# Start-up work moved between queues: metadata loads onto the SP queue behind the keys, and the zeroing of the odd half of agg split between VectorE and ScalarE

A Trainium2 kernel in raw Bass, reviewed for correctness before it was run.

## The reference

~~~python
import numpy as np
import jax
import jax.numpy as jnp
def _softmax(x, axis=-1):
    return jax.nn.softmax(x, axis=axis)
def _gelu(x):
    return jax.nn.gelu(x, approximate=True)
def _silu(x):
    return jax.nn.silu(x)
def _sigmoid(x):
    return jax.nn.sigmoid(x)
def _layernorm(x, axis=-1, eps=1e-05):
    m = jnp.mean(x, axis=axis, keepdims=True)
    v = jnp.var(x, axis=axis, keepdims=True)
    return (x - m) / jnp.sqrt(v + eps)
def _scatter_add(tgt, idx, src, axis=0):
    return tgt.at[idx].add(src)
def _segment_sum(src, seg, n):
    return jax.ops.segment_sum(src, seg, n)
kernel_name = 'mk_gnn_preln_d1_gnn_r8_fca230'
def setup_inputs(seed: int=0):
    np.random.seed(seed)
    _w = jnp.asarray
    def _rec_inputs():
        import jax
        import jax.numpy as jnp
        _gk = jax.random.key(seed)
        x = -0.000202 + 1 * jax.random.normal(jax.random.fold_in(_gk, 1), (6250, 64), jnp.float32)
        _s = jax.random.randint(jax.random.fold_in(_gk, 2), (100000,), 0, 6250, jnp.int32)
        _d = jax.random.randint(jax.random.fold_in(_gk, 3), (100000,), 0, 6250, jnp.int32)
        _loop = jnp.arange(6250, dtype=jnp.int32)
        src = jnp.concatenate([_s, _d, _loop])
        dst = jnp.concatenate([_d, _s, _loop])
        _o = jnp.argsort(dst, stable=True)
        src = src[_o]
        dst = dst[_o]
        edge_attr_64 = -5.16925e-05 + 1.00005 * jax.random.normal(jax.random.fold_in(_gk, 11), (206250, 64), jnp.float32)
        return (x, src, dst, edge_attr_64)
    x, src, dst, edge_attr_64 = _rec_inputs()
    def _L0_gnn_setup():
        import jax, jax.numpy as jnp
        import numpy as np
        N_NODES = 12500
        N_EDGES = 200000
        D = 64
        key = jax.random.key(seed)
        ks = jax.random.split(key, 7)
        x = jax.random.normal(ks[0], (N_NODES, D), dtype=jnp.float32)
        edge_index = jax.random.randint(ks[1], (2, N_EDGES), 0, N_NODES, dtype=jnp.int64)
        edge_attr = jax.random.normal(ks[2], (N_EDGES, D), dtype=jnp.float32)
        s = 1.0 / np.sqrt(D)
        W1 = jax.random.normal(ks[3], (D, D), dtype=jnp.float32) * s
        b1 = jnp.zeros((D,), dtype=jnp.float32)
        W2 = jax.random.normal(ks[4], (D, D), dtype=jnp.float32) * s
        b2 = jnp.zeros((D,), dtype=jnp.float32)
        return {'x': x, 'edge_index': edge_index, 'edge_attr': edge_attr, 'W1': W1, 'b1': b1, 'W2': W2, 'b2': b2}
    _L0_gnn_all = _L0_gnn_setup()
    _L0_gnn_in = {k: v for k, v in _L0_gnn_all.items() if k in ('W1', 'b1', 'W2', 'b2')}
    del _L0_gnn_all
    return {'x': x, 'src': src, 'dst': dst, 'edge_attr_64': edge_attr_64, 'L0_gnn_W1': _L0_gnn_in['W1'], 'L0_gnn_b1': _L0_gnn_in['b1'], 'L0_gnn_W2': _L0_gnn_in['W2'], 'L0_gnn_b2': _L0_gnn_in['b2']}
def reference(x, src, dst, edge_attr_64, L0_gnn_W1, L0_gnn_b1, L0_gnn_W2, L0_gnn_b2):
    import jax
    import jax.numpy as jnp
    def _L0_gnn_ref(x, edge_index, edge_attr, W1, b1, W2, b2):
        import jax, jax.numpy as jnp
        import numpy as np
        N_NODES = 12500
        N_EDGES = 200000
        D = 64
        src = edge_index[0]
        dst = edge_index[1]
        msg = jax.nn.relu(x[src] + edge_attr)
        agg = jax.ops.segment_sum(msg, dst, num_segments=x.shape[0])
        h = x + agg
        h = jax.nn.relu(h @ W1 + b1)
        return h @ W2 + b2
    edge_index = jnp.stack([src, dst])
    h = jnp.maximum(_layernorm(x, axis=-1), 0.0)
    x = x + _L0_gnn_ref(h, edge_index, edge_attr_64, L0_gnn_W1, L0_gnn_b1, L0_gnn_W2, L0_gnn_b2)
    return x
_drawn_inputs = setup_inputs
def setup_inputs(seed=0):
    import zlib
    import numpy as np
    out = dict(_drawn_inputs(seed))
    spreads = {'L0_gnn_b1': (0.0, 0.8), 'L0_gnn_b2': (0.0, 0.8)}
    factors = {}
    for name, (base, spread) in spreads.items():
        noise = np.random.default_rng([zlib.crc32(name.encode()), seed]).standard_normal(out[name].shape)
        drawn = base * np.exp(spread * noise) if base else spread * noise
        out[name] = jnp.asarray(drawn.astype(out[name].dtype))
    for name, factor in factors.items():
        out[name] = (out[name] * factor).astype(out[name].dtype)
    return out
~~~

## The kernel before

This version passed the check below.

Parts that the change does not touch are left out, as marked.

~~~python
from contextlib import ExitStack
import numpy as np
import concourse.bass as bass
from concourse import mybir
from concourse.alu_op_type import AluOpType as ALU
ACT = mybir.ActivationFunctionType
F32 = mybir.dt.float32
I32 = mybir.dt.int32
U8 = mybir.dt.uint8
AX_X = mybir.AxisListType.X
P = 128
D = 64
EPS = 1e-5
ROW_BYTES = 4 * D
N_NODES = 6250
N_EDGES = 206250
NODES_PER_PART = -(-N_NODES // P)
NODES_PAD = NODES_PER_PART * P
GROUP = 7
N_GROUPS = NODES_PER_PART // GROUP
assert N_GROUPS * GROUP == NODES_PER_PART
TILES_PER_CHUNK = 13
CHUNK = TILES_PER_CHUNK * P
N_CHUNKS = -(-N_EDGES // CHUNK)
EDGES_PAD = N_CHUNKS * CHUNK
SLOTS = 4
PAIR = 2
PAIRS = SLOTS // PAIR
TURNS = N_CHUNKS // SLOTS
assert TURNS * SLOTS == N_CHUNKS
MARGIN = 8
WIN = 64
AGG_COLS = MARGIN + NODES_PAD + WIN
BLOCK = 64
ENDS = 2
SEGMENT_STEPS = 3
N_BLOCKS = NODES_PAD // BLOCK
BANK = 512
TURN_ROWS = (4, GROUP - 4)
TURNS_BESIDE = ((0, 1), (2, 3), (4, 5), (6,))
FIRST_HALF = 4
NEAR_CHUNKS, FAR_CHUNKS = slice(0, 3 * SLOTS), slice(3 * SLOTS, N_CHUNKS)
PART = 192
FIRST_PART_TURN = 2
LOOP_PARTS = TURNS - FIRST_PART_TURN
LOOP_NODES = LOOP_PARTS * PART
LAST_NODES = 6048
END_PARTS = ((LOOP_NODES, LAST_NODES), (LAST_NODES, NODES_PAD))
END_COLS = NODES_PAD - LOOP_NODES
PENULT, LAST = LOOP_PARTS, LOOP_PARTS + 1
N_PARTS = LOOP_PARTS + len(END_PARTS)
PARTS = [(k * PART, (k + 1) * PART) for k in range(LOOP_PARTS)] + list(END_PARTS)
LAST_CHUNK = -(-LAST_NODES * N_EDGES // (N_NODES * CHUNK)) + 1
assert LOOP_NODES < LAST_NODES and N_CHUNKS - SLOTS < LAST_CHUNK < N_CHUNKS
WEIGHT_LOADS = 9
PE_MAX = 4
END_LATE = 3
END_EARLY = TILES_PER_CHUNK - END_LATE
CHUNKS_FREE = 2
CANDS_FREE = CHUNKS_FREE * PE_MAX
CAND = GROUP
ROWS_AT = (28, 16)
ROWS_A_LOAD = 16
ROW_TILES = (TURNS - 1) * PAIRS * sum(ROWS_AT) // P
def row_chunk(k):
    half = -(-P * (k + 1) // sum(ROWS_AT)) - 1
    return half // PAIRS + 1, half % PAIRS * PAIR + (k + 1) % PAIR
ROW_CHUNKS = [row_chunk(k) for k in range(ROW_TILES)]
PE_SPARED = ROW_CHUNKS[2::5]
assert (TURNS - 1, SLOTS - 1) not in ROW_CHUNKS and len(set(ROW_CHUNKS)) == ROW_TILES
assert len(PE_SPARED) % PE_MAX == 0
KEY_BLOCKS = N_GROUPS
KEYS_BEHIND = 1
POOL_LOW = 3
NEAR_GROUPS = sum(len(g) for g in TURNS_BESIDE[:3])
PAIRED = -(-GROUP // 2)
WAKES = 8
KEYS_AFTER = 3
DVE_ZEROS = 3000
CAND_BANKS = 4
F16 = mybir.dt.float16
BF16 = mybir.dt.bfloat16
SCALE = 2048.0
assert D ** 0.5 * SCALE < 65504
ROUND = 1.5 * 2.0 ** 23
def pe_tiles(t, u):
    return PE_MAX - int((t, u) in PE_SPARED) if (t, u) != (0, 0) else 0
def row_tiles(t, u):
    return int((t, u) in ROW_CHUNKS)
def pool_tiles(t, u):
    return TILES_PER_CHUNK - pe_tiles(t, u) - row_tiles(t, u)
def pe_before(t, u, i=0):
    return sum(pe_tiles(c // SLOTS, c % SLOTS) for c in range(t * SLOTS + u)) + i
def pool_through(t, u):
    return sum(pool_tiles(k, u) for k in range(t + 1))
def rows_through(t, u):
    return P * (sum(k <= t for k, slot in ROW_CHUNKS if slot == u))
def row_before(k):
    t, u = ROW_CHUNKS[k]
    before = [turn for turn, slot in ROW_CHUNKS[:k] if slot == u]
    return before[-1] * SLOTS + u if before else None
def cand_bank(t, u, i):
    return pe_before(t, u, i) % CAND_BANKS
def bank_uses_before(t, u, i):
    before = pe_before(t, u, i)
    return before - CAND_BANKS + 1 if before >= CAND_BANKS else None
def row_share(t, h, edges):
    begin = ((t - 1) * PAIRS + h) * sum(ROWS_AT) + (ROWS_AT[0] if edges else 0)
    return range(begin, min(begin + ROWS_AT[edges], P * ROW_TILES))
def x_piece(g):
    return slice(g * PAIRED * P, (g + 1) * PAIRED * P)
def build(nc, x_nodes, x_cols, x_t, src_t, src_rows, src_keys, src_cands, dst_t, base_t, edges_t, w1, b1, w2, b2, out):
    h_table = nc.dram_tensor("h_table", [NODES_PAD, D], F32, kind="Internal").ap()
    h_bytes = h_table.rearrange("n d -> (n d)").bitcast(U8)
    h_store = h_table.rearrange("(a p b) d -> p a (b d)", a=N_GROUPS, p=P)
    key_table = nc.dram_tensor("key_table", [P, P * PE_MAX], F16, kind="Internal").ap()
    with ExitStack() as ctx:
        def sb(name, shape, dt=F32):
            return ctx.enter_context(nc.sbuf_tensor(name, shape, dt))
        def sem(name):
            return ctx.enter_context(nc.semaphore(name))
# ... lines 122 to 150 left out
        iota_p = sb("iota_p", [P, 1], I32)
        iota_f = sb("iota_f", [P, P])
        iota_pf = sb("iota_pf", [P, 1])
        ident = sb("ident", [P, P])
        ones_col = sb("ones_col", [P, 1])
        dst_i = sb("dst_i", [P, N_CHUNKS, TILES_PER_CHUNK], I32)
        base_i = sb("base_i", [P, N_CHUNKS], I32)
        base_f = sb("base_f", [P, N_CHUNKS])
        side = sb("side", [P, N_CHUNKS, ENDS, TILES_PER_CHUNK])
# ... lines 160 to 184 left out
        row_pick = sb("row_pick", [P, PAIR, P], F16)
        src_c = sb("src_c", [P, N_CHUNKS, PE_MAX], I32)
        cand_mask = sb("cand_mask", [P, N_CHUNKS * PE_MAX, CAND])
        key_iota_i = sb("key_iota_i", [P, KEY_BLOCKS], I32)
# ... lines 189 to 201 left out
        picked = [sb(f"picked{i}", [P, D, CAND]) for i in range(PE_MAX)]
        agg = sb("agg", [2 * D, AGG_COLS])
        w1_sb = sb("w1_sb", [2 * D, D])
        w2_sb = sb("w2_sb", [2 * D, D])
# ... lines 206 to 214 left out
        ps_edge = ctx.enter_context(nc.psum_tensor("ps_edge", [P, 2 * BANK], F32))
        ps = [ctx.enter_context(nc.psum_tensor(f"ps{i}", [P, BANK], F32)) for i in range(2)] + \
            [ps_edge[:, i * BANK:(i + 1) * BANK] for i in range(2)]
        edge_near = ps_edge[:, 0:TILES_PER_CHUNK * D].rearrange("p (r d) -> p r d", d=D)
        ps_cand = [ctx.enter_context(nc.psum_tensor(f"ps_cand{i}", [P, BANK], F32)) for i in range(CAND_BANKS)]
# ... lines 220 to 222 left out
        x_loaded = [sem(f"x_loaded{g}") for g in range(N_GROUPS)]
        meta_loaded = sem("meta_loaded")
        keys_loaded = sem("keys_loaded")
        near_centred = sem("near_centred")
        near_squared = sem("near_squared")
# ... lines 228 to 233 left out
        store_begun = sem("store_begun")
        part_ends_made = sem("part_ends_made")
        weights_loaded = sem("weights_loaded")
        consts_made = sem("consts_made")
        iota_made = sem("iota_made")
        odd_half_zeroed = sem("odd_half_zeroed")
        ident_made = sem("ident_made")
        dve_step = sem("dve_step")
        centred = sem("centred")
# ... lines 243 to 308 left out
        def gather_rows(rows, idx, tiles, signal, released=None):
            for r in range(tiles):
                if released is not None and r in released:
                    nc.gpsimd.wait_ge(cands_ready, released[r])
                nc.gpsimd.indirect_dma_start(
                    out=rows[:, r, :], out_offset=None, in_=h_table,
                    in_offset=bass.IndirectOffsetOnAxis(ap=idx[:, r:r + 1], axis=0),
# ... lines 316 to 323 left out
        def iota_grid(n):
            return iota_f[:, 0:n].unsqueeze(1).to_broadcast([P, TILES_PER_CHUNK, n])
        def alone(t, u):
            return isinstance(t, int) and (t, u) == (TURNS - 1, SLOTS - 1)
# ... lines 328 to 344 left out
        def first_layer(nodes, n, out, done):
            layer_of(agg[:, MARGIN + nodes:MARGIN + nodes + n], n, out, done)
        def layer_of(nodes, n, out, done):
            for half in range(2):
                last = nc.tensor.matmul(out[half * D:(half + 1) * D, :], w1_sb[:, :],
                                        nodes[:, half * (n // 2):(half + 1) * (n // 2)], start=True, stop=True)
            last.then_inc(done, 1)
        def first_relu(out, bank, ready):
            nc.scalar.activation(out, bank, ACT.Relu, bias=b1_sb[:, 0:1]).then_inc(ready, 1)
        def second_layer(z1, out, done):
            for half in range(2):
                rows = slice(half * D, (half + 1) * D)
                last = nc.tensor.matmul(out[rows, :], w2_sb[rows, :], z1[rows, :], start=True, stop=True)
            last.then_inc(done, 1)
        def add_residual(out, x, bank, ready):
            nc.vector.scalar_tensor_tensor(out=out, in0=bank, scalar=b2_sb[:, 0:1], in1=x, op0=ALU.add,
                                           op1=ALU.add).then_inc(ready, 1)
        part_bank = [ps[1][:, k * (PART // 2):(k + 1) * (PART // 2)] for k in range(2)]
        def end_cols(part):
            start, stop = END_PARTS[part - LOOP_PARTS]
            return slice((start - LOOP_NODES) // 2, (stop - LOOP_NODES) // 2)
        def end_bank(part, layer):
            start, stop = END_PARTS[part - LOOP_PARTS]
            return ps_cand[2 * (part - LOOP_PARTS) + layer][:, 0:(stop - start) // 2]
        def first_end_layer(part, done):
            first_layer(END_PARTS[part - LOOP_PARTS][0], END_PARTS[part - LOOP_PARTS][1] - END_PARTS[part - LOOP_PARTS][0],
                        end_bank(part, 0), done)
        block = ctx.enter_context(nc.Block())
        @block.sync
        def _(sp):
            sp.dma_start(x_c[:, x_piece(1)], x_cols[:, x_piece(1)]).then_inc(x_loaded[1], 16)
            sp.dma_start(idx_all[:, 0:SLOTS, :], src_t[:, 0:SLOTS, :]).then_inc(first_idx_loaded, 16)
            for g in range(3, N_GROUPS, 2):
                sp.dma_start(x_c[:, x_piece(g)], x_cols[:, x_piece(g)]).then_inc(x_loaded[g], 16)
            sp.dma_start(src_k[:, :], src_keys).then_inc(keys_loaded, 16)
            for h in range(PAIRS):
                sp.dma_start(edge_pair[h][:, :, :, :], edges_t[:, h * PAIR:(h + 1) * PAIR, :, :]
                             ).then_inc(edge_loaded[h], 16)
            for g in range(N_GROUPS):
                sp.wait_ge(h_ready, g + 1)
                sp.dma_start(h_store[:, g, :], h_a[:, group_rows(g), :].rearrange("p b d -> p (b d)")
                             ).then_inc(h_stored, 16)
            sp.wait_ge(keys_made, 1)
            sp.dma_start(key_table, key_h[:, :]).then_inc(keys_stored, 16)
            sp.wait_ge(keys_stored, 16)
            for h in range(1, PAIRS):
                sp.dma_start(key_pair[h][:, :, :].rearrange("p c e -> p (c e)"),
                             key_table[h * PAIR:(h + 1) * PAIR].rearrange("c e -> (c e)").partition_broadcast(P)
                             ).then_inc(key_loaded[h], 16)
            def fetch_rows(rows):
                while len(rows):
                    k, p = rows.start // P, rows.start % P
                    n = min(ROWS_A_LOAD, len(rows), P - p)
                    if p == 0 and row_before(k) is not None:
                        sp.wait_ge(summed, row_before(k) + 1 + SLOTS)
                    _, places = nc.values_load_multi_w_load_instructions(
                        row_at[k:k + 1, p:p + n], engines=(mybir.EngineType.SP,), min_val=0,
                        max_val=(NODES_PAD - 1) * ROW_BYTES,
                        skip_runtime_bounds_check_because="the sources are node numbers")
                    for i, place in enumerate(places):
                        sp.dma_start(gath_bytes[ROW_CHUNKS[k][1]][p + i:p + i + 1, 0:ROW_BYTES],
                                     h_bytes[bass.ds(place, ROW_BYTES)].unsqueeze(0)
                                     ).then_inc(rows_landed[ROW_CHUNKS[k][1]], 16)
                    rows = rows[n:]
            def load_pair(t, h):
                rows = bass.ds(t * SLOTS + h * PAIR, PAIR)
# ... lines 411 to 414 left out
                sp.dma_start(key_pair[h][:, :, :].rearrange("p c e -> p (c e)"),
                             key_table[rows].rearrange("c e -> (c e)").partition_broadcast(P)
                             ).then_inc(key_loaded[h], 16)
                fetch_rows(row_share(t, h, False))
# ... lines 419 to 455 left out
            sp.wait_ge(flag_ready, 1)
            flag = sp.value_load(outside_i[0:1, 0:1], min_val=0, max_val=P)
            with sp.If(flag > 0):
                with sp.Fori(0, N_CHUNKS) as c:
                    sp.wait_ge(g_free, c + 1)
                    sp.dma_start(idx_again[:, :].rearrange("p (c r) -> p c r", c=1), src_t[:, bass.ds(c, 1), :]
                                 ).then_inc(g_idx_loaded, 16)
                    sp.dma_start(edge_pair[0][:, 0:1, :, :], edges_t[:, bass.ds(c, 1), :, :]).then_inc(g_edge_loaded, 16)
                sp.wait_ge(out_stored, 16 * N_PARTS)
                with sp.Fori(0, LOOP_PARTS) as k:
                    sp.dma_start(part_x[:, :], x_t[:, bass.ds(k * (PART // 2), PART // 2)]).then_inc(again_loaded, 16)
                    sp.wait_ge(again_out, k + 1)
                    sp.sem_inc(store_begun, 1)
                    sp.dma_start(out[:, bass.ds(k * (PART // 2), PART // 2)], part_out[:, :]).then_inc(again_stored, 16)
                    sp.wait_ge(again_stored, k * 16 + 16)
                    sp.sem_inc(store_begun, 1)
                store_end(PENULT, again_out, PENULT + 1, again_stored)
                store_end(LAST, again_out, LAST + 1, again_stored)
                sp.wait_ge(again_stored, 16 * N_PARTS)
            sp.wait_ge(out_stored, 16 * N_PARTS)
        @block.gpsimd
        def _(pool):
            nc.gpsimd.iota(iota_i[:, :], [[1, P]], base=0, channel_multiplier=0).then_inc(iota_made, 1)
            nc.gpsimd.iota(iota_p[:, :], [[0, 1]], base=0, channel_multiplier=1).then_inc(iota_made, 1)
            nc.gpsimd.iota(key_iota_i[:, :], [[P, KEY_BLOCKS]], base=0, channel_multiplier=1).then_inc(iota_made, 1)
            part_ends = part_ends_i[:, :].rearrange("p (t u) -> p t u", u=SLOTS)
            nc.gpsimd.iota(part_ends[:, :, 0:1], [[PART, TURNS], [0, 1]], base=-PART, channel_multiplier=0
                           ).then_inc(part_ends_made, 1)
            nc.gpsimd.iota(part_ends[:, :, 1:SLOTS], [[PART, TURNS], [0, SLOTS - 1]], base=0, channel_multiplier=0
                           ).then_inc(part_ends_made, 1)
            pool.wait_ge(part_ends_made, 2)
            nc.gpsimd.memset(agg[D:2 * D, DVE_ZEROS:], 0.0).then_inc(odd_half_zeroed, 1)
            def gather_first():
                for r in range(TILES_PER_CHUNK):
                    nc.gpsimd.indirect_dma_start(
                        out=slot_rows(0, 0)[:, r, :], out_offset=None, in_=x_nodes,
                        in_offset=bass.IndirectOffsetOnAxis(ap=idx_all[:, 0, r:r + 1], axis=0),
                    ).then_inc(gathered[0], 16)
            def gather_chunk(t, u):
                if (t, u) == (1, 0):
                    pool.wait_ge(late_idx_loaded, 16)
                pool.wait_ge(summed, t * SLOTS + (u + 1))
                n, m, k = pool_tiles(t, u), pe_tiles(t, u), row_tiles(t, u)
                released = {i * n // m: pe_before(t, u, i) + 1 for i in range(m)}
                if not alone(t, u):
                    gather_rows(slot_rows(t, u)[:, k:, :], idx_all[:, t * SLOTS + u, k:], n, gathered[u], released)
                    return
                early = n - END_LATE
                gather_rows(slot_rows(t, u)[:, m:, :], idx_all[:, t * SLOTS + u, m:], early, gathered[u],
                            {r: count for r, count in released.items() if r < early})
                gather_rows(slot_rows(t, u)[:, END_EARLY:, :], idx_all[:, t * SLOTS + u, END_EARLY:], END_LATE, gathered_late,
                            {r - early: count for r, count in released.items() if r >= early})
            pool.sem_inc(summed, SLOTS)
            pool.sem_inc(cands_ready, CANDS_FREE)
            pool.wait_ge(first_idx_loaded, 16)
            gather_first()
            pool.wait_ge(h_stored, 16 * N_GROUPS)
            for t in range(TURNS):
                for u in range(SLOTS):
                    if (t, u) != (0, 0):
                        gather_chunk(t, u)
            pool.wait_ge(flag_ready, 1)
            flag = pool.value_load(outside_i[0:1, 0:1], min_val=0, max_val=P)
            with pool.If(flag > 0):
                with pool.Fori(0, N_CHUNKS) as c:
                    pool.wait_ge(g_free, c + 1)
                    pool.wait_ge(g_idx_loaded, c * 16 + 16)
                    pool.sem_inc(slot_taken, 1)
                    gather_rows(gath[0], idx_again, TILES_PER_CHUNK, g_gathered)
        @block.scalar
        def _(act):
            for g in range(0, N_GROUPS, 2):
                act.dma_start(x_c[:, x_piece(g)], x_cols[:, x_piece(g)]).then_inc(x_loaded[g], 16)
            act.dma_start(dst_i[:, :, :], dst_t).then_inc(meta_loaded, 16)
            act.dma_start(base_i[:, :], base_t.partition_broadcast(P)).then_inc(meta_loaded, 16)
            act.dma_start(src_c[:, :, :], src_cands).then_inc(meta_loaded, 16)
            act.wait_ge(consts_made, 1)
            nc.scalar.activation(root_seen[:, :], eps_col[:, :], ACT.Sqrt)
            def square(g):
                act.wait_ge(centred, g + 1)
                nc.scalar.activation(x_sq[:, group_rows(g), :], group_bank[g], ACT.Square
                                     ).then_inc(squared, 1)
            def deviation(groups):
                j = slice(groups[0] * GROUP, (groups[-1] + 1) * GROUP)
                act.wait_ge(summed_sq, groups[-1] + 1)
                nc.scalar.activation(row_std[:, j], row_ssq[:, j], ACT.Sqrt, bias=eps_col[:, 0:1],
                                     scale=1.0 / D).then_inc(std_ready, 1)
            for g in range(FIRST_HALF + 1):
                square(g)
            deviation(range(FIRST_HALF))
            for g in range(FIRST_HALF + 1, N_GROUPS):
                square(g)
            deviation(range(FIRST_HALF, N_GROUPS))
            def spread_keys():
                act.wait_ge(keys_spread, 1)
                nc.scalar.activation(key[1], keys_bank[:, 0:P * PE_MAX], ACT.Copy).then_inc(key_loaded[0], 16)
            for g in range(N_GROUPS):
                act.wait_ge(h_ready, g + 1)
                nc.scalar.activation(table_hi[:, g, :, :], h_a[:, group_rows(g), :].rearrange("p b d -> p d b"),
                                     ACT.Copy, scale=SCALE).then_inc(table_hi_made, 1)
                if g == KEYS_BEHIND:
                    spread_keys()
            agg_rows = agg[0:D, MARGIN:MARGIN + NODES_PAD].rearrange("d (a p b) -> d a b p", a=N_GROUPS, b=GROUP)
            def copy_turned(g):
                for k, n in enumerate(TURN_ROWS):
                    b = sum(TURN_ROWS[:k])
                    act.wait_ge(turned, g * len(TURN_ROWS) + k + 1)
                    nc.scalar.activation(agg_rows[:, g, b:b + n, :],
                                         ps[turn_bank(g, k)][0:D, 0:n * P].rearrange("d (b p) -> d b p", p=P),
                                         ACT.Copy).then_inc(turned_copied, 1)
            def copy_edges(t, u):
                if u % PAIR == 0 or first(t):
                    act.wait_ge(edge_loaded[u // PAIR], t * 16 + 16)
                nc.scalar.activation(edge_near, edge[u], ACT.Copy).then_inc(edge_copied, 1)
            def key_differences(t, u):
                n = pe_tiles(t, u) * P
                if u % PAIR == 0 or first(t):
                    act.wait_ge(key_loaded[u // PAIR], t * 16 + 16)
                if u >= 2 or not first(t):
                    act.wait_ge(cands_ready, pe_before(*back(t, u, 1)) + CANDS_FREE)
                for a in range(KEY_BLOCKS):
                    last = nc.scalar.activation(keyhot[u % 2][:, a, 0:n], key[u][:, P * PE_MAX - n:], ACT.Abs,
                                                bias=key_bias[:, a:a + 1])
                last.then_inc(key_distances, 1)
            def key_hots(t, u):
                n = pe_tiles(t, u) * P
                act.wait_ge(key_distances, t * SLOTS + u - 1)
                nc.scalar.activation(keyhot[u % 2][:, :, 0:n], keyhot[u % 2][:, :, 0:n], ACT.Relu,
                                     bias=hot_bias[:, 0:1], scale=-1.0 / SCALE).then_inc(act_hots, 1)
            def compare_keys(t, u):
                key_differences(t, u)
# ... lines 587 to 593 left out
            def near_deviation():
                act.wait_ge(near_summed, 1)
                nc.scalar.activation(near_std[:, :], near_ssq[:, :], ACT.Sqrt, bias=eps_col[:, 0:1], scale=1.0 / D
                                     ).then_inc(near_std_ready, 1)
            act.sem_inc(act_hots, 2)
# ... lines 599 to 647 left out
        def _(dve):
# ... lines 649 to 660 left out
            nc.vector.tensor_copy(iota_pf[:, :], iota_p[:, :])
            then(nc.vector.tensor_copy(iota_f[:, :], iota_i[:, :]))
            nc.vector.tensor_scalar(ident[:, :], iota_f[:, :], iota_pf[:, 0:1], None,
                                    ALU.is_equal).then_inc(ident_made, 1)
            dve.wait_ge(ident_made, 1)
            for half in (slice(0, D), slice(D, 2 * D)):
                nc.vector.memset(centring[half, D - half.start:2 * D - half.start], 0.0).then_inc(centring_made, 1)
                nc.vector.tensor_scalar(centring[half, half], ident[half, half], -1.0 / D, None, ALU.add
                                        ).then_inc(centring_made, 1)
            nc.vector.tensor_scalar(row_pick[:, 1, :], iota_pf[:, 0:1].to_broadcast([P, P]), 1.0, None, ALU.is_equal
                                    ).then_inc(row_picked, 1)
            nc.vector.memset(agg[D:2 * D, 0:DVE_ZEROS], 0.0).then_inc(odd_half_zeroed, 1)
            def quotient(out, steps_of, n):
                then(nc.vector.tensor_scalar(steps_of[0], n, 1.0 / CAND, -(CAND // 2) / CAND, ALU.mult, ALU.add))
# ... lines 675 to 690 left out
            def scaled(g):
                nc.vector.scalar_tensor_tensor(
                    out=h_a[:, group_rows(g), :], in0=group_bank[g], scalar=0.0,
                    in1=row_rstd[:, group_rows(g)].unsqueeze(2).to_broadcast([P, GROUP, D]),
                    op0=ALU.max, op1=ALU.mult).then_inc(h_ready, 1)
            for g in range(FIRST_HALF + 1):
                if g == KEYS_AFTER:
                    dve.wait_ge(keys_loaded, 16)
                    quotient(key_h[:, :], quot_k, src_k[:, :]).then_inc(keys_made, 1)
                square_sums(g)
# ... lines 701 to 717 left out
            def candidate_masks(t):
                n = SLOTS * PE_MAX
                return nc.vector.tensor_tensor(cand_mask[:, bass.ds(t * n, n), :],
                                               cand[:, bass.ds(t * SLOTS, SLOTS), :].rearrange("p c r -> p (c r)").unsqueeze(2)
                                               .to_broadcast([P, n, CAND]),
                                               iota_f[:, 0:CAND].unsqueeze(1).to_broadcast([P, n, CAND]),
                                               ALU.is_equal).then_inc(masks_made, 1)
            def candidate_numbers():
                then(nc.vector.tensor_copy(src_cf[:, :, :], src_c[:, :, :]))
                then(quotient(quot_c0[:, :, :], (quot_c0[:, :, :], quot_c1[:, :, :]), src_cf[:, :, :]))
                then(nc.vector.scalar_tensor_tensor(out=cand[:, :, :], in0=quot_c0[:, :, :], scalar=-float(CAND),
                                                    in1=src_cf[:, :, :], op0=ALU.mult, op1=ALU.add))
            def sides(chunks, k):
                r = k * (TILES_PER_CHUNK - 1)
                then(nc.vector.tensor_tensor(side[:, chunks, k, :], dst_i[:, chunks, :], dst_i[:, chunks, r:r + 1]
                                             .to_broadcast([P, chunks.stop - chunks.start, TILES_PER_CHUNK]),
                                             ALU.is_equal))
            def window_places(chunks):
                then(nc.vector.tensor_tensor(offset[:, chunks, :], dst_i[:, chunks, 0:TILES_PER_CHUNK:TILES_PER_CHUNK - 1],
                                             base_i[:, chunks].unsqueeze(2)
                                             .to_broadcast([P, chunks.stop - chunks.start, ENDS]), ALU.subtract))
                nc.vector.tensor_copy(place[:, chunks, 0], offset[:, chunks, 0])
                then(nc.vector.scalar_tensor_tensor(out=place[:, chunks, 1], in0=side[:, chunks, 0, TILES_PER_CHUNK - 1],
# ... lines 741 to 745 left out
            def outside_edges():
                then(nc.vector.tensor_reduce(place_max[:, :], place[:, :, :], mybir.AxisListType.XY, ALU.max))
                then(nc.vector.tensor_reduce(place_min[:, :], place[:, :, :], mybir.AxisListType.XY, ALU.min))
                then(nc.vector.tensor_copy(base_f[:, :], base_i[:, :]))
                dve.wait_ge(part_ends_made, 2)
                then(nc.vector.tensor_tensor(room[:, :], base_i[:, :], part_ends_i[:, :], ALU.subtract))
                then(nc.vector.tensor_reduce(least_room[:, :], room[:, :], AX_X, ALU.min))
                then(nc.vector.tensor_reduce(last_base[:, :], base_f[:, LAST_CHUNK:], AX_X, ALU.min))
# ... lines 754 to 769 left out
            def mask_candidates(t, u, i):
# ... lines 771 to 773 left out
                nc.vector.tensor_tensor(picked[i][:, :, :],
                                        ps_cand[cand_bank(t, u, i)][:, 0:D * CAND].rearrange("p (d b) -> p d b", b=CAND),
                                        mask.to_broadcast([P, D, CAND]), ALU.mult).then_inc(masked, 1)
            def add_candidates(t, u, i):
                column = i if alone(t, u) else TILES_PER_CHUNK - pe_tiles(t, u) + i
                dve.wait_ge(masked, pe_before(t, u, i) + 1)
                nc.vector.tensor_reduce(slot_rows(t, u)[:, column, :], picked[i][:, :, :], AX_X, ALU.add).then_inc(selected, 1)
            def window_onehot(t, u):
                c = t * SLOTS + u
                if u % 2 and not first(t):
                    dve.wait_ge(scattered, c - SLOTS + 1)
                nc.vector.tensor_tensor(onehot[u][:, :, :], iota_f[:, 0:WIN].unsqueeze(1).to_broadcast([P, ENDS, WIN]),
                                        place[:, bass.ds(c, 1), :].rearrange("p c k -> p (c k)").unsqueeze(2)
                                        .to_broadcast([P, ENDS, WIN]),
                                        ALU.is_equal)
            def combine(t, u, between=None, ready=None):
# ... lines 790 to 813 left out
            def part_edges(t, u):
                dve.wait_ge(summed, t * SLOTS + (u + 1 + SLOTS))
                for k in range(ENDS):
                    last = nc.vector.scalar_tensor_tensor(
                        out=parts[:, k, :, :], in0=(edge_near if near(t, u) else edge_sum).rearrange("p r d -> p d r"),
                        scalar=0.0,
                        in1=side[:, bass.ds(t * SLOTS + u, 1), k, :].rearrange("p c r -> p (c r)").unsqueeze(1)
                        .to_broadcast([P, D, TILES_PER_CHUNK]), op0=ALU.max, op1=ALU.mult)
                last.then_inc(parted, 1)
            def add_parts(t, u):
# ... lines 824 to 844 left out
            def end_products(c, cols, summed_through):
# ... lines 846 to 850 left out
                for k in range(ENDS):
                    last = nc.vector.scalar_tensor_tensor(
                        out=rows_of[:, k, cols, :], in0=edge_near[:, cols, :], scalar=0.0,
                        in1=side[:, c, k, cols].unsqueeze(2).to_broadcast([P, cols.stop - cols.start, D]),
                        op0=ALU.max, op1=ALU.mult)
                last.then_inc(parted, 1)
            def window_base(t, u):
                return dve.value_load(base_i[0:1, bass.ds(t * SLOTS + u, 1)], min_val=0, max_val=N_NODES - 1)
            def accumulate(t, u, base=None, scattered_through=0, behind=False):
                if base is None:
# ... lines 861 to 864 left out
                window = bass.ds(base + MARGIN, WIN)
                nc.vector.tensor_tensor(agg[:, window], agg[:, window],
                                        scatter_window(t, u), ALU.add).then_inc(accumulated, 1)
            def chunk(t, u, since=2, between=None, late=(6, 5)):
# ... lines 869 to 875 left out
            def near_centre():
# ... lines 877 to 879 left out
                nc.vector.tensor_tensor(slot_rows(0, 0), slot_rows(0, 0),
                                        near_mean[:, :].unsqueeze(2).to_broadcast([P, TILES_PER_CHUNK, D]),
                                        ALU.subtract).then_inc(near_centred, 1)
            def near_square_sums():
                dve.wait_ge(near_squared, 1)
                nc.vector.tensor_reduce(near_ssq[:, :], msg, AX_X, ALU.add).then_inc(near_summed, 1)
            def near_scaled():
                dve.wait_ge(near_std_ready, 1)
                then(nc.vector.reciprocal(near_rstd[:, :], near_std[:, :]))
                then(nc.vector.scalar_tensor_tensor(
                    out=slot_rows(0, 0), in0=slot_rows(0, 0), scalar=0.0,
                    in1=near_rstd[:, :].unsqueeze(2).to_broadcast([P, TILES_PER_CHUNK, D]), op0=ALU.max, op1=ALU.mult))
            near_centre()
            dve.wait_ge(meta_loaded, 16 * 3)
            candidate_numbers()
            candidate_masks(0)
# ... lines 896 to 912 left out
            chunk(1, 0)
            dve.wait_ge(odd_half_zeroed, 2)
            nc.vector.memset(agg[0:D, 0:MARGIN], 0.0)
            dve.wait_ge(turned_copied, N_GROUPS * len(TURN_ROWS))
            nc.vector.memset(agg[0:D, MARGIN + NODES_PAD:], 0.0).then_inc(accumulated, 1)
            for u in range(SLOTS):
                if u > 0:
# ... lines 920 to 964 left out
            with dve.If(flag > 0):
# ... lines 966 to 971 left out
                for k, seen in enumerate((stray, stray_lo)):
                    nc.vector.tensor_tensor(seen[:, :, :], side[:, :, k, :], offset[:, :, k].unsqueeze(2)
                                            .to_broadcast([P, N_CHUNKS, TILES_PER_CHUNK]), ALU.mult).then_inc(g_step, 1)
                dve.wait_ge(g_step, 4)
                nc.vector.tensor_tensor(stray_lo[:, :, :], stray[:, :, :], stray_lo[:, :, :], ALU.max).then_inc(g_step, 1)
                dve.wait_ge(g_step, 5)
                nc.vector.scalar_tensor_tensor(out=stray_lo[:, :, :], in0=dst_i[:, :, :], scalar=1.0,
                                               in1=stray_lo[:, :, :], op0=ALU.add, op1=ALU.mult).then_inc(g_step, 1)
                dve.wait_ge(g_step, 6)
                nc.vector.tensor_tensor(stray[:, :, :], dst_i[:, :, :], stray_lo[:, :, :], ALU.subtract).then_inc(g_step, 1)
                dve.wait_ge(g_step, 7)
                nc.vector.memset(stray_lo[:, 0, 0:1], 0.0).then_inc(g_free, 1)
                with dve.Fori(0, N_CHUNKS) as c:
# ... lines 985 to 992 left out
                    with dve.Fori(0, N_BLOCKS) as b:
                        done = c * N_BLOCKS + b
                        dve.wait_ge(g_step, done + c + 8)
                        nc.vector.tensor_tensor(stray_hot, iota_grid(BLOCK),
                                                stray_rel[:, :].unsqueeze(2).to_broadcast([P, TILES_PER_CHUNK, BLOCK]),
                                                ALU.is_equal).then_inc(g_onehot, 1)
                        dve.wait_ge(g_onehot, done + 1)
# ... lines 1000 to 1002 left out
                        block = bass.ds(b * BLOCK + MARGIN, BLOCK)
                        nc.vector.tensor_tensor(agg[:, block], agg[:, block], ps[0][:, 0:BLOCK], ALU.add).then_inc(g_accumulated, 1)
                        dve.wait_ge(g_accumulated, done + 1)
                with dve.Fori(0, LOOP_PARTS) as k:
                    nc.vector.tensor_copy(again_nodes, agg[:, bass.ds(k * PART + MARGIN, PART)]).then_inc(again_copied, 1)
                    dve.wait_ge(again_layer2, k + 1)
                    dve.wait_ge(again_loaded, k * 16 + 16)
# ... lines 1010 to 1160 left out
def kernel(x, src, dst, edge_attr_64, L0_gnn_W1, L0_gnn_b1, L0_gnn_W2, L0_gnn_b2):
# ... lines 1162 to 1179 left out
    arrays = {
# ... lines 1181 to 1185 left out
        "src_keys": src_keys,
        "src_cands": src_pe.transpose(2, 0, 1),
        "dst_t": dst.reshape(N_CHUNKS, P, TILES_PER_CHUNK).transpose(1, 0, 2),
        "base_t": dst[::CHUNK],
        "edges_t": edges.reshape(N_CHUNKS, P, TILES_PER_CHUNK, D).transpose(1, 0, 2, 3),
        "w1": np.asarray(L0_gnn_W1),
# ... lines 1192 to 1197 left out
    args = [nc.dram_tensor(name, a.shape, mybir.dt.from_np(a.dtype), kind="ExternalInput").ap()
            for name, a in arrays.items()]
    args.append(nc.dram_tensor("out", [2 * D, NODES_PAD // 2], F32, kind="ExternalOutput").ap())
# ... lines 1201 to 1206 left out
~~~

## The change

The change rebalances the start of the kernel. The loads of `src_c`, `dst_i` and `base_i` leave the ScalarE queue and go out from SP once the source keys have landed, so that they do not compete with the node features and keys that are needed first. GpSimd no longer clears part of `agg`, so it can begin its first gathers at once. VectorE clears 4500 columns of the odd half instead of 3000, and ScalarE clears the rest after its last square, with a zero-scaled Copy of a broadcast column.

~~~diff
--- before.py
+++ after.py
@@ -75,9 +75,9 @@
 NEAR_GROUPS = sum(len(g) for g in TURNS_BESIDE[:3])
 PAIRED = -(-GROUP // 2)
 WAKES = 8
 KEYS_AFTER = 3
-DVE_ZEROS = 3000
+DVE_ZEROS = 4500
 CAND_BANKS = 4
 F16 = mybir.dt.float16
 BF16 = mybir.dt.bfloat16
 SCALE = 2048.0
@@ -376,8 +376,12 @@
             sp.dma_start(idx_all[:, 0:SLOTS, :], src_t[:, 0:SLOTS, :]).then_inc(first_idx_loaded, 16)
             for g in range(3, N_GROUPS, 2):
                 sp.dma_start(x_c[:, x_piece(g)], x_cols[:, x_piece(g)]).then_inc(x_loaded[g], 16)
             sp.dma_start(src_k[:, :], src_keys).then_inc(keys_loaded, 16)
+            sp.wait_ge(keys_loaded, 16)
+            sp.dma_start(src_c[:, :, :], src_cands).then_inc(meta_loaded, 16)
+            sp.dma_start(dst_i[:, :, :], dst_t).then_inc(meta_loaded, 16)
+            sp.dma_start(base_i[:, :], base_t.partition_broadcast(P)).then_inc(meta_loaded, 16)
             for h in range(PAIRS):
                 sp.dma_start(edge_pair[h][:, :, :, :], edges_t[:, h * PAIR:(h + 1) * PAIR, :, :]
                              ).then_inc(edge_loaded[h], 16)
             for g in range(N_GROUPS):
@@ -482,10 +486,8 @@
             nc.gpsimd.iota(part_ends[:, :, 0:1], [[PART, TURNS], [0, 1]], base=-PART, channel_multiplier=0
                            ).then_inc(part_ends_made, 1)
             nc.gpsimd.iota(part_ends[:, :, 1:SLOTS], [[PART, TURNS], [0, SLOTS - 1]], base=0, channel_multiplier=0
                            ).then_inc(part_ends_made, 1)
-            pool.wait_ge(part_ends_made, 2)
-            nc.gpsimd.memset(agg[D:2 * D, DVE_ZEROS:], 0.0).then_inc(odd_half_zeroed, 1)
             def gather_first():
                 for r in range(TILES_PER_CHUNK):
                     nc.gpsimd.indirect_dma_start(
                         out=slot_rows(0, 0)[:, r, :], out_offset=None, in_=x_nodes,
@@ -525,11 +527,8 @@
         @block.scalar
         def _(act):
             for g in range(0, N_GROUPS, 2):
                 act.dma_start(x_c[:, x_piece(g)], x_cols[:, x_piece(g)]).then_inc(x_loaded[g], 16)
-            act.dma_start(dst_i[:, :, :], dst_t).then_inc(meta_loaded, 16)
-            act.dma_start(base_i[:, :], base_t.partition_broadcast(P)).then_inc(meta_loaded, 16)
-            act.dma_start(src_c[:, :, :], src_cands).then_inc(meta_loaded, 16)
             act.wait_ge(consts_made, 1)
             nc.scalar.activation(root_seen[:, :], eps_col[:, :], ACT.Sqrt)
             def square(g):
                 act.wait_ge(centred, g + 1)
@@ -544,8 +543,11 @@
                 square(g)
             deviation(range(FIRST_HALF))
             for g in range(FIRST_HALF + 1, N_GROUPS):
                 square(g)
+            act.wait_ge(ident_made, 1)
+            nc.scalar.activation(agg[D:2 * D, DVE_ZEROS:], iota_f[D:2 * D, 0:1].to_broadcast([D, AGG_COLS - DVE_ZEROS]),
+                                 ACT.Copy, scale=0.0).then_inc(odd_half_zeroed, 1)
             deviation(range(FIRST_HALF, N_GROUPS))
             def spread_keys():
                 act.wait_ge(keys_spread, 1)
                 nc.scalar.activation(key[1], keys_bank[:, 0:P * PE_MAX], ACT.Copy).then_inc(key_loaded[0], 16)
~~~

## The check

The check is the build for the chip, then a run in the instruction-level simulator with its race detector on. The run must end, and the outputs must be finite and agree with the reference within bounds. The ways it can end:

A. it passes
B. a data race: two accesses to the same memory (SBUF, PSUM or DRAM) that nothing orders, a PSUM bank conflict among them
C. a semaphore race: a wait that different increments can meet, or an increment or clear that is not ordered with a wait and can change what the wait sees
D. deadlock or hang: instructions wait on each other for ever, whether the build finds the cycle, the simulator stops, or the run times out
E. NaN or inf turns up in an output or on the way
F. wrong values: finite, but they differ from the reference by more than the check allows
G. a read of memory that was never written or still holds another tile's data, or an access out of bounds
H. the build refuses the kernel: no space, an operand or instruction that the hardware rules do not allow, or a check of the builder such as low-precision accumulation
I. the chip stops the program with an error

## The review, before the run

**Zeroing of `agg[D:2*D, :]`.** `AGG_COLS` is 8 + 6272 + 64 = 6344. VectorE writes columns 0 to 4499 (`agg[D:2 * D, 0:DVE_ZEROS]`) and ScalarE writes 4500 to 6343, which is 1844 columns. The ranges share one constant, so they meet without gap or overlap. The even half, which `copy_turned` and two VectorE memsets write, lies on partitions 0 to 63 and is untouched.

The first use of the odd half is the `accumulate` read-modify-write. It comes after `dve.wait_ge(odd_half_zeroed, 2)`. Exactly two increments exist, one from the VectorE memset and one now from ScalarE in place of GpSimd. The wait equals the total, so no single increment can satisfy it early. `first_layer` reads `agg` only once accumulation has taken place.

**The input of the ScalarE Copy.** It reads `iota_f[D:2*D, 0:1]`. VectorE writes `iota_f` under `then(...)`, then reads it to make `ident`, and that instruction increments `ident_made`. ScalarE runs `act.wait_ge(ident_made, 1)` first, so the read follows the write through that chain. No shown line writes `iota_f` again.

Column 0 of the iota is 0 because the pattern is `[[1, P]]` with base 0 and `channel_multiplier=0`. The result is therefore 0 whatever the scale, and no NaN can enter. Input and output are both [64, 1844] fp32 and start at partition 64. A zero-step broadcast is an ordinary free-dimension pattern, and Copy with a scale is already used for `table_hi`.

**Deadlock through ScalarE.** The new instruction stands after `square(6)` and before the second `deviation`. It waits only on `ident_made`, which VectorE raises early without needing ScalarE. VectorE asks for `odd_half_zeroed` only after `chunk(1, 0)`, long after it has supplied what the squares need. A cycle would need some engine to wait for the zeroing before producing something that ScalarE waits for ahead of the Copy, such as `centred` or `summed_sq`, and no such wait is shown.

**Metadata loads.** Three DMAs still add 16 each to `meta_loaded`, and the shown wait is `dve.wait_ge(meta_loaded, 16 * 3)`. Only the full count passes it, so the changed issue order and unordered completion do not matter. The readers are `candidate_numbers`, `sides`, `window_places`, `outside_edges`, `window_base` and the `dve.If(flag > 0)` block; the first is called directly after that wait, and the others run on the same engine. The destinations are separate SBUF tensors. SP and ScalarE both use hardware descriptor generation, and SP already issues `partition_broadcast` loads.

**SP's new wait.** `sp.wait_ge(keys_loaded, 16)` waits for a DMA that SP has just issued and that depends on nothing. VectorE waits on the same value, and neither wait consumes it. Edge loads and later stores start later but keep their semaphores.

**Removed GpSimd wait.** `pool.wait_ge(part_ends_made, 2)` is gone. GpSimd never reads `part_ends_i`. Its consumer is `room` in `outside_edges`, which has its own `dve.wait_ge(part_ends_made, 2)`. The gathers depend on `first_idx_loaded`, `late_idx_loaded`, `h_stored`, `summed` and `cands_ready`, and those in the `pool.If(flag > 0)` block also on `flag_ready`, `g_free` and `g_idx_loaded`, none of which used the removed wait. The initial `sem_inc` calls on `summed` and `cands_ready` stay in the same program order relative to the gathers.

**Other checks.** No PSUM tensor is touched by the new code, so no bank conflict is added. There is no new SBUF allocation. The 4500-column memset and the 1844-column Copy are within instruction size limits. Copy needs no special table. The arithmetic of the result is unchanged.

**Least trusted place.** The removed GpSimd wait deserves the least trust, because a left-out line could rely on it indirectly. An iota consumer that leaned on the old memset's increment would be such a case. The shown consumer has its own wait, and the only shown wait on `odd_half_zeroed` comes late in VectorE's stream. The hidden TensorE block is the second doubt, should it wait on the zeroing early.

Chances: A 0.93, B 0.025, C 0.01, D 0.012, E 0.003, F 0.005, G 0.005, H 0.008, I 0.002.

Forecast: A

## The result

The version passed the check. It also gave the right result on a Trainium2 chip.

## Which parts matter

Each of these was run through the same check:

- the change without its part at lines 380 to 380 (from `for h in range(PAIRS):`) of the kernel before: deadlocked ("DeadlockException: Deadlock detected! / simulate(): machine quiescent with 57 timeline(s) still parked — deadlock: /   core 0 I-12468: parked on SemWait { wait: SyncWait { sync_type: semaphore, id: 111, ant_name: Some("near_summed"), wait_mode: sem_ge_imm, wait_value: Some(1), wait_reg: None }, receive_overhead_ns: 8 }")
- the change without its part at lines 486 to 487 (from `pool.wait_ge(part_ends_made, 2)`) of the kernel before: failed with a data race ("RaceCondition: Single-core race (core 0) / WRITE(agg) without proper synchronization with prior op WRITE(agg) which is Pool instruction #11, but this WRITE is only synchronized with Pool instructions through #8. / Prior Instruction I-8409 :  PL Memset wait:S[part_ends_made]>=2 out=[dt.float32@agg_set+410516:[[6344, 64], [1, 1844]]] mode=Const constant=0  update:S[odd_half_zeroed]++1")
- the change without its part at lines 529 to 531 (from `act.dma_start(dst_i[:, :, :], dst_t).then_inc(meta_loaded, 16)`) of the kernel before: failed with a data race ("RaceCondition: Single-core race (core 0) / WRITE(src_c) without proper synchronization with prior op WRITE(src_c) that updates meta_loaded to 48, but this WRITE only waited on meta_loaded >= 0. Both are SDMA packets (numbered per (queue, engine) ring, over the whole run, in the order their producers registered them): prior is packets on HWDGE queue of Activation (qActDynamicHW) engines 0,1,2,3,4,5,6,7,8,9,10,11,12,13,14,15 (#6 on engine 0); current is packets on HWDGE queue of SP (qSPDynamicHW) engines 0,1,2,3,4,5,6,7,8,9,10,11,12,13,14,15 (#5 on engine ")

## Why

The change moves four pieces of start-up work between engines. It passes because each moved writer was deleted at its old place and added once at its new one, so both semaphore totals and the whole cleared range stay the same, and the waits shown order the new places.

**`meta_loaded`.** Three loads add 16 each, now all from SP, and the vector engine runs `dve.wait_ge(meta_loaded, 16 * 3)`. The wait equals the full total of 48, so neither issue order nor completion order matters.

Two partial runs test both sides of this move:
- With the SP lines left out, no line shown raises `meta_loaded`. In vector code, `near_centre()` comes first, then the wait for 48. The call of `near_square_sums` must come later, because only `near_scaled`'s definition and `near_centre()` stand between its definition and that wait. ScalarE is the waiter in `near_deviation`, at `act.wait_ge(near_summed, 1)`. The vector engine is the holder, stopped before it can raise `near_summed`. The tool reports a park on `near_summed` >= 1.
- With the old ScalarE loads kept, the race detector reports two writes of `src_c`, one from the Activation queue and one from the SP queue. The message says the later write "only waited on meta_loaded >= 0". The total would also have been 96, so a mix of loads could have met 48.

**The odd half of `agg`.** `AGG_COLS` is 8 + 6272 + 64 = 6344. VectorE clears columns 0 to 4499 and ScalarE clears 4500 to 6343, which is 1844 columns. Both bounds use `DVE_ZEROS`, so the ranges meet and do not overlap. `dve.wait_ge(odd_half_zeroed, 2)` needs both increments, and exactly two exist.

Keeping the GpSimd memset fails with a race on `agg`. The prior write is the Pool memset with pattern `[1, 1844]`, which is the range the ScalarE Copy now writes. The printed text does not name the later instruction, but that Copy fits: its one new wait is `ident_made`, and that chain reaches only GpSimd's earlier iotas. With a third increment the count of 2 could also be met before one of the three writes had finished, so a late write of zeros could wipe sums already accumulated (not run).

**The zeros themselves.** The Copy reads column 0 of `iota_f` on partitions 64 to 127. That column is 0 from an iota with `base=0` and `channel_multiplier=0`. `act.wait_ge(ident_made, 1)` orders the read, because the VectorE instruction that raises `ident_made` itself reads the finished `iota_f`. Without that wait, the squares before the Copy may already order the read, since `centring` is made from `ident` and `centred` seems to follow from it; the TensorE lines are left out, so this is not settled (not run). With a source that could hold NaN or inf, `scale=0.0` would not give 0 (not run).

**Added and removed waits.** `sp.wait_ge(keys_loaded, 16)` follows the load that raises it in the same SP stream, so it cannot block for ever. The dropped `pool.wait_ge(part_ends_made, 2)` protected no GpSimd read in the lines shown, and `outside_edges` keeps its own wait before it reads `part_ends_i`.

**Not settled.** No run left out only the ScalarE Copy. By count, `odd_half_zeroed` would stop at 1 and the vector engine would hang at 2 (not run). No run kept `DVE_ZEROS` at 3000 with the rest of the change. The ranges would still meet, so only the balance of work should differ (not run). Nothing shown says how much time the change saves.

## On a chip

The result states that this version also gave the right values on a Trainium2 chip, so the main question a simulator pass leaves is answered for that report. Its speed on a chip is shown by nothing. The Trainium skill's "DMA: Bandwidth & Descriptors" says that DMA completions are not FIFO per issuing engine, and the one wait for the full 48 does not depend on their order.

## The review in hindsight

The forecast was right. The deciding step was counting increments at both moved places: "Exactly two increments exist, one from the VectorE memset and one now from ScalarE in place of GpSimd", and "Three DMAs still add 16 each to `meta_loaded`". The partial runs confirm that these replacements matter. Keeping the old writer races in both places, and dropping the new SP loads deadlocks.

The check of the Copy's input was also sound, because it followed `ident_made` back to the write of `iota_f` and established that column 0 holds 0.

The least trust went to the removed GpSimd wait. The review had already closed most of that doubt by quoting `dve.wait_ge(part_ends_made, 2)` in `outside_edges`. The partial runs that failed all concern the pairing of a moved writer with its deleted original, which the review treated as counts. It did not say that a leftover writer would also race on the bytes themselves.

## What to carry to other kernels

When work moves from one engine or queue to another, check that the old writer is gone and the new one exists. In the runs here, a leftover writer raced on `agg` or `src_c`, and a missing one left a full-total wait unmet and deadlocked the kernel. Recount every increment against the wait, and check that split ranges meet exactly. Then find the wait that orders the new engine behind the producer of its input.
